# A change to a kernel

A Trainium2 kernel in raw Bass. Each change is traced through the code before it is run; then its result is given, and at the end why.

## The inputs

The reference program's inputs, by name, type and shape:

~~~text
L0_attn_a_x: float32 [16, 512, 256]
L0_attn_a_in_proj_w: float32 [256, 1024]
L0_attn_a_in_proj_b: float32 [1024]
L0_attn_a_conv_w: float32 [512, 1, 4]
L0_attn_a_conv_b: float32 [512]
L0_attn_a_x_proj_w: float32 [512, 544]
L0_attn_a_x_proj_b: float32 [544]
L0_attn_a_dt_proj_w: float32 [16, 512]
L0_attn_a_dt_proj_b: float32 [512]
L0_attn_a_D: float32 [512]
L0_attn_a_out_proj_w: float32 [512, 256]
L0_attn_a_out_proj_b: float32 [256]
L0_attn_b_w_q: float32 [256, 256]
L0_attn_b_w_k: float32 [256, 256]
L0_attn_b_w_v: float32 [256, 256]
L0_ffn_Wr: float32 [256, 8]
L0_ffn_W1: float32 [8, 256, 1024]
L0_ffn_b1: float32 [8, 1024]
L0_ffn_W2: float32 [8, 1024, 256]
L0_ffn_b2: float32 [8, 256]
~~~

## The kernel

This version passes the check below. Parts that the changes do not touch are left out, as marked.

~~~python
from contextlib import ExitStack
import numpy as np
import concourse.bass as bass
from concourse import mybir
ACT = mybir.ActivationFunctionType
ALU = mybir.AluOpType
AX = mybir.AxisListType
F32 = mybir.dt.float32
BF16 = mybir.dt.bfloat16
F32R = mybir.dt.float32r
U32 = mybir.dt.uint32
P = 128
B, T, C = 16, 512, 256
NT, NC = T // P, C // P
DI, NS, DC = 512, 16, 4
ND = DI // P
E, H, K = 8, 1024, 2
NH = H // P
CAP = int(T / E * 1.25)
HALF = B // 2
ROWS = HALF * CAP
NR = ROWS // P
SLOTS = 2 * E * ROWS
EPS = 1e-5
FAR = float(2 * SLOTS)
# ... lines 26 to 30 left out
DEEP = 4
ADDED = (5, 9, 17, 18, 19, 20, 21, 22, 23, 26, 27)
XW = DI + 48
class Count:
    def __init__(self, sem, per, ahead=0):
        self.sem, self.per, self.ahead = sem, per, ahead
    def grant(self, eng):
        eng.sem_inc(self.sem, self.per * self.ahead)
    def at(self, row, n):
        value = (row + self.ahead) * self.per + n
        return max(value, 0) if isinstance(value, int) else value
LOGITS = 1
MASK = LOGITS + 2 * NT + 2
# ... lines 44 to 53 stand in the diff
        self.below, self.e8 = sb("r_below", [P, NT, 8]), sb("r_e8", [P, NT, 8])
        self.esum, self.einv = sb("r_esum", [P, NT]), sb("r_einv", [P, NT])
        self.prob = sb("r_prob", [P, NT, K])
        self.mpos, self.pos = sb("r_mpos", [P, NT, K, E]), sb("r_pos", [P, NT, K])
        self.keep, self.cpos = sb("r_keep", [P, NT, K]), sb("r_cpos", [P, NT, K])
        self.slot, self.dead = sb("r_slot", [P, NT, K]), sb("r_dead", [P, NT, K])
        self.send = sb("r_send", [P, NT * K], U32)
        self.steps = Count(sem("r_steps"), ROUTE_STEPS)
        self.held = Count(sem("r_held"), 1)
        self.x_mm, self.x_ev = Count(sem("r_x_mm"), NC), Count(sem("r_x_ev"), NC)
        self.l_mm, self.p_mm = Count(sem("r_l_mm"), 1), Count(sem("r_p_mm"), 1)
        self.mask_ready = Count(sem("r_mask_ready"), 1)
        self.below_ready, self.e8_ready = Count(sem("r_below_ready"), 1), Count(sem("r_e8_ready"), 1)
        self.done = Count(sem("r_done"), 1)
        self.pool_held = Count(sem("r_pool_held"), 1)
        self.sent = Count(sem("r_sent"), 16 * NT * K)
class Norm:
    def __init__(self, sb, sem, k, name):
        self.k = k
        self.stats, self.ln = sb(name + "_stats", [P, NT, 6]), sb(name + "_ln", [P, 6, NT])
        self.steps = Count(sem(name + "_steps"), NT + 6)
        self.rstd_ready = Count(sem(name + "_rstd_ready"), 1)
        self.ready = Count(sem(name + "_ready"), NT)
def norm_stats(dve, n, x, row):
    done = n.steps
# ... lines 79 to 84 left out
    dve.tensor_tensor(diff, me, mo, ALU.subtract).then_inc(done.sem, 1)
    dve.scalar_tensor_tensor(sq, m2e, C * EPS, m2o, ALU.add, ALU.add).then_inc(done.sem, 1)
# ... lines 87 to 90 left out
    dve.scalar_tensor_tensor(var, sq, 1.0 / C, diff, ALU.mult, ALU.add).then_inc(done.sem, 1)
def norm_rstd(pool, n, row):
    pool.wait_ge(n.steps.sem, n.steps.at(row, NT + 6))
    pool.tensor_tensor(n.ln[:, 5, :], n.ln[:, 4, :], n.k.minus_half[:], ALU.pow).then_inc(n.rstd_ready.sem, 1)
def norm_apply(dve, n, x, xn, row):
    dve.wait_ge(n.rstd_ready.sem, n.rstd_ready.at(row, 1))
# ... lines 97 to 109 stand in the diff
    act.wait_ge(r.l_mm.sem, r.l_mm.at(row - 1, 1))
    act.activation(r.xnT[:, k, :], r.xbanks[k], ACT.Copy).then_inc(r.x_ev.sem, 1)
def route_logits(pe, r, row):
    pe.wait_ge(r.x_ev.sem, r.x_ev.at(row, NC))
    pe.wait_ge(r.done.sem, r.done.at(row - 1, 1))
    for j in range(NT):
        for k in range(NC):
            mm = pe.matmul(r.lbank[:, j * E:(j + 1) * E], r.xnT[:, k, j * P:(j + 1) * P], r.k.w_router[:, k, :],
                           start=(k == 0), stop=(k == NC - 1))
    mm.then_inc(r.l_mm.sem, 1)
def route_best(dve, r, row):
    done = r.steps
    dve.wait_ge(r.l_mm.sem, r.l_mm.at(row, 1))
    dve.tensor_copy(r.logits[:], r.lbank[:, 0:NT * E].rearrange("p (j e) -> p j e", e=E)).then_inc(done.sem, 1)
# ... lines 124 to 132 left out
    dve.tensor_tensor(r.below[:], r.best[:], r.best[:, :, 0:1].to_broadcast([P, NT, 8]),
                      ALU.subtract).then_inc(r.below_ready.sem, 1)
# ... lines 135 to 145 left out
def route_places(pe, r, row):
    pe.wait_ge(r.mask_ready.sem, r.mask_ready.at(row, 1))
    for j in range(NT):
        for i in range(j + 1):
            mm = pe.matmul(r.pbank[:, j * E:(j + 1) * E], r.k.ones[:] if i < j else r.k.earlier[:], r.maskb[:, i, :],
                           start=(i == 0), stop=(i == j))
    mm.then_inc(r.p_mm.sem, 1)
def route_slots(dve, r, row):
    done = r.steps
# ... lines 155 to 159 left out
    places = r.pbank[:, 0:NT * E].rearrange("p (j e) -> p j e", e=E).unsqueeze(2).to_broadcast([P, NT, K, E])
# ... lines 161 to 172 left out
    base = r.k.row_base[:, bass.ds(row, 1)].unsqueeze(2).to_broadcast([P, NT, K])
    dve.wait_ge(done.sem, done.at(row, PLACES + 6))
    dve.tensor_tensor(r.slot[:], r.slot[:], base, ALU.add).then_inc(done.sem, 1)
    share = r.k.share[:, bass.ds(row, 1), :].rearrange("p a (j k) -> p (a j) k", k=K)
    fetch = r.k.fetch[:, bass.ds(row, 1), :].rearrange("p a (j k) -> p (a j) k", k=K)
    dve.tensor_tensor(share, r.prob[:], r.keep[:], ALU.mult).then_inc(done.sem, 1)
    dve.wait_ge(done.sem, done.at(row, PLACES + 7))
# ... lines 180 to 191 stand in the diff
def columns(ap):
    return ap.rearrange("(m p) -> p m", p=P)
def build_kit(nc, ctx, w):
    k = Kit()
    def sb(name, shape, dt=F32):
        return ctx.enter_context(nc.sbuf_tensor(name, shape, dt))
    def sem(name):
        return ctx.enter_context(nc.semaphore(name))
    k.ident, k.identb = sb("ident", [P, P]), sb("identb", [P, P], BF16)
    k.earlier, k.ones = sb("earlier", [P, P], BF16), sb("ones", [P, P], BF16)
    k.future = sb("future", [P, T], BF16)
# ... lines 203 to 206 left out
    k.share, k.fetch = sb("share", [P, B, NT * K]), sb("fetch", [P, B, NT * K], U32)
    k.zero = sb("zero", [P, 4 * C])
    def dram(name, shape):
        return nc.dram_tensor(name, shape, F32, kind="Internal").ap()
    k.slots, k.results = dram("slots", (SLOTS, C)), dram("results", (SLOTS, C))
    k.x1, k.x3 = dram("x_after_mamba", (B, T, C)), dram("x_after_attention", (B, T, C))
    k.b_rows = dram("b_rows", (2, NS, T))
    made, shaped, loaded = sem("made"), sem("shaped"), sem("kit_loaded")
    with nc.Block() as block:
        @block.gpsimd
        def _(pool):
            for t, v in ((k.ident, 0.0), (k.identb, 0.0), (k.earlier, 0.0), (k.ones, 1.0), (k.future, 0.0),
# ... lines 219 to 221 left out
            for t in (k.ident, k.identb):
                pool.affine_select(out=t[:], in_=t[:], compare_op=ALU.not_equal, fill=1.0, base=0,
# ... lines 224 to 234 left out
        def _(sp):
            sp.dma_start(k.w_router[:], w["Wr"].rearrange("(k p) e -> p k e", p=P)).then_inc(loaded, 16)
            for turn in range(2 * E):
                sp.dma_start(k.b1[:, turn, :], columns(w["b1"][turn % E])).then_inc(loaded, 16)
            sp.wait_ge(loaded, 16 * (1 + 2 * E))
    return k
def mamba_phase(nc, k, w):
    with ExitStack() as ctx:
        def sb(name, shape, dt=F32):
            return ctx.enter_context(nc.sbuf_tensor(name, shape, dt))
        def sem(name):
            return ctx.enter_context(nc.semaphore(name))
# ... lines 247 to 251 left out
        xt, xnT = sb("xt", [P, NT, C]), sb("xnT", [P, NC, T])
        norm = Norm(sb, sem, k, "norm")
# ... lines 254 to 261 left out
        ys = ctx.enter_context(nc.psum_tensor("ys", [P, ND, T], F32))
        ring = ctx.enter_context(nc.psum_tensor("ring", [P, 2, T], F32))
        ob = ctx.enter_context(nc.psum_tensor("ob", [P, 2, T], F32))
        tail_of_xc = xc[:, :, DC - 1:]
        r = Router(sb, sem, k, [ob[:, 0, :], ob[:, 1, :]], ob[:, 0, :], ob[:, 1, :])
        loaded, cleared, dt_cleared, halved = sem("loaded"), sem("cleared"), sem("dt_cleared"), sem("halved")
        bias_one, zeroed = sem("bias_one"), sem("zeroed")
        x_ld, x1_ld, x1_st = Count(sem("x_ld"), 16), Count(sem("x1_ld"), 16), Count(sem("x1_st"), 16)
# ... lines 270 to 272 left out
        TJ, IJ, SJ = 0, NC, NC + ND
        DJ = SJ + 2
        UJ = [SJ + 1] + [DJ + ND + m for m in range(ND - 1)]
# ... lines 276 to 290 left out
        def load_consts(sp):
            ws = [(w_in[:], w["in_proj_w"].rearrange("(k p) n -> p k n", p=P)),
# ... lines 293 to 300 left out
            for dst, src in ws:
                sp.dma_start(dst, src).then_inc(loaded, 16)
            sp.wait_ge(dt_cleared, 1)
            sp.dma_start(w_dt[0:NS, :], w["dt_proj_w"]).then_inc(loaded, 16)
            sp.dma_start(w_dt[NS:NS + 1, :], w["dt_proj_b"].rearrange("(a n) -> a n", a=1)).then_inc(loaded, 16)
            sp.wait_ge(bias_one, 2)
            sp.dma_start(b_db[0:NS, :], w["x_proj_b"][0:NS].rearrange("(n a) -> n a", a=1)).then_inc(loaded, 16)
            sp.dma_start(b_db[32:48, :], w["x_proj_b"][NS:2 * NS].rearrange("(n a) -> n a", a=1)).then_inc(loaded, 16)
        def load_x(sp, row):
            sp.wait_ge(job_mm.sem, job_mm.at(row - 1, TJ + NC))
            sp.dma_start(xt[:], w["x"][row].rearrange("(j p) c -> p j c", p=P)).then_inc(x_ld.sem, 16)
        def load_x1(sp, row):
            sp.wait_ge(r.norm.ready.sem, r.norm.ready.at(row - 1, NT))
# ... lines 314 to 340 left out
        def input_step(pool, row, par, s):
            g, dt, part = step_of(s)
# ... lines 343 to 349 left out
        def turned(act, row, par, c):
            act.wait_ge(job_mm.sem, job_mm.at(row, TJ + c + 1))
            act.activation(xnT[:, c, :], ring[:, (par + TJ + c) % 2, :], ACT.Copy).then_inc(job_ev.sem, 1)
# ... lines 353 to 400 left out
        def decay_step(act, row, par, s):
            g, dt, part = step_of(s)
# ... lines 403 to 463 left out
        def turn(pe, row, par, c):
            bank = job_bank(pe, row, par, TJ + c)
            pe.wait_ge(norm.ready.sem, norm.ready.at(row, NT))
            for j in range(NT):
                mm = pe.transpose(bank[:, j * P:(j + 1) * P], xt[:, j, c * P:(c + 1) * P], k.ident[:])
            mm.then_inc(job_mm.sem, 1)
        def in_proj(pe, row, par, job, m):
            bank = job_bank(pe, row, par, job)
            pe.wait_ge(job_ev.sem, job_ev.at(row, TJ + NC))
            for c in range(NC):
                mm = pe.matmul(bank, w_in[:, c, m * P:(m + 1) * P], xnT[:, c, :], start=(c == 0), stop=(c == NC - 1))
            mm.then_inc(job_mm.sem, 1)
        def x_proj_small(pe, row, par, half):
            bank = job_bank(pe, row, par, SJ) if half == 0 else ring[:, (par + SJ) % 2, :]
            pe.wait_ge(xc_ready.sem, xc_ready.at(row, (half + 1) * ND // 2))
            for d in range(half * ND // 2, (half + 1) * ND // 2):
                mm = pe.matmul(bank[0:48, :], w_x[:, d, DI:], hx[:, d, :], start=(d == 0), stop=(d == ND - 1))
            if half == 1:
                mm.then_inc(job_mm.sem, 1)
        def x_proj(pe, row, par, m, half):
            bank = job_bank(pe, row, par, UJ[m]) if half == 0 else ring[:, (par + UJ[m]) % 2, :]
            for d in range(half * ND // 2, (half + 1) * ND // 2):
                mm = pe.matmul(bank, w_x[:, d, m * P:(m + 1) * P], hx[:, d, :], start=(d == 0), stop=(d == ND - 1))
            if half == 1:
                mm.then_inc(job_mm.sem, 1)
        def dt_proj(pe, row, par, m):
            bank = job_bank(pe, row, par, DJ + m)
            pe.wait_ge(job_ev.sem, job_ev.at(row, SJ + 1))
            pe.matmul(bank, w_dt[:, m * P:(m + 1) * P], db[0:32, :], start=True, stop=True).then_inc(job_mm.sem, 1)
        def sum_step(pe, row, s):
            g, dt, part = step_of(s)
# ... lines 495 to 501 left out
            for i in range(terms):
                mm = pe.matmul(ys[:, dt, :], k.ident[:], hs[:, s % DEEP, i, :], start=(g == 0 and part == 0 and i == 0),
                               stop=(g == NG - 1 and part == GN // SN - 1 and i == terms - 1))
            mm.then_inc(summed.sem, 1)
        def out_proj(pe, row, par, j):
# ... lines 507 to 510 left out
            for d in range(ND):
                mm = pe.matmul(ob[:, h, q * C:(q + 1) * C], sz[:, par, d, j * P:(j + 1) * P], w_out[:, d, :],
# ... lines 513 to 523 left out
        def is_row(row, n):
            return isinstance(row, int) and row == n
# ... lines 526 to 529 left out
        with nc.Block() as block:
# ... lines 531 to 637 left out
            def _(dve):
                dve.wait_ge(loaded, 16 * CONSTS)
# ... lines 640 to 644 left out
                def first_part(row, par, s):
                    if s == 0:
                        dve.wait_ge(x_ld.sem, x_ld.at(row, 16))
# ... lines 648 to 698 left out
            def _(pe):
                pe.wait_ge(loaded, 16 * CONSTS)
# ... lines 701 to 719 left out
                def one_row(row, par):
                    for s in range(STEPS):
# ... lines 722 to 724 left out
                        if not first(row):
# ... lines 726 to 728 left out
                            if s == 21:
                                for c in range(NC):
                                    route_transpose(pe, r, row - 1, c)
# ... lines 732 to 740 left out
                for c in range(NC):
                    route_transpose(pe, r, B - 1, c)
                route_logits(pe, r, B - 1)
                route_places(pe, r, B - 1)
class Mixer:
    def __init__(self, sb, sem, name, k, copies, ahead, first=0):
        self.k, self.copies, self.first = k, copies, first
        self.index = sb(name + "_index", [P, copies, NT * K], U32)
        self.got, self.share = sb(name + "_got", [P, copies, NT * K, C]), sb(name + "_share", [P, NT * K])
        self.index_ready = Count(sem(name + "_index_ready"), 1)
# ... lines 751 to 778 stand in the diff
            return ctx.enter_context(nc.sbuf_tensor(f"{name}_{n}", shape, dt))
        def sem(n):
            return ctx.enter_context(nc.semaphore(f"{name}_{n}"))
        TURNS = 2 * E
        HN = 2
        HW = ROWS // HN
        TJ = 3
        WP = 4
        HB = 4
        w1, w2 = sb("w1", [P, 2, NC, H]), sb("w2", [P, NH, C])
        w1_hi, w1_lo = (sb(n, [P, 2, NC, H], F32R) for n in ("w1_hi", "w1_lo"))
        w2_hi, w2_lo = (sb(n, [P, 2, NH, C], F32R) for n in ("w2_hi", "w2_lo"))
        b1, b2 = sb("b1", [P, 2, NH]), sb("b2", [P, 2, C])
        rows = sb("rows", [P, 2, NR, C])
# ... lines 793 to 795 left out
        y = sb("y", [P, 2, NR, C])
        tbank = ctx.enter_context(nc.psum_tensor(name + "_tbank", [P, 2, 512], F32))
        hbank = ctx.enter_context(nc.psum_tensor(name + "_hbank", [P, 4, 512], F32))
        ybank = ctx.enter_context(nc.psum_tensor(name + "_ybank", [P, 2, 512], F32))
        if out is not None:
            xa, xo = sb("xa", [P, 2, NT, C]), sb("xo", [P, 2, NT, C])
            mixer = Mixer(sb, sem, "mix", k, 1, 1)
            x_ld = [Count(sem(f"x_ld{i}"), 16) for i in range(2)]
            xo_st = [Count(sem(f"xo_st{i}"), 16, ahead=1) for i in range(2)]
        w1_loaded, w2_loaded = [Count(sem(f"w1_loaded{i}"), 16) for i in range(2)], Count(sem("w2_loaded"), 16)
        loaded = [Count(sem(f"loaded{i}"), 32) for i in range(2)]
        w_hi, w_lo = Count(sem("w_hi"), 2 * WP), Count(sem("w_lo"), 2 * WP, ahead=2)
        stored, y_free = Count(sem("stored"), 16), Count(sem("y_free"), 1)
        b1_ready = Count(sem("b1_ready"), 1)
        t_mm, t_hi, t_lo = Count(sem("t_mm"), TJ), Count(sem("t_hi"), TJ), Count(sem("t_lo"), TJ, ahead=1)
# ... lines 811 to 813 left out
        def load(sp, turn, par, e):
            sp.wait_ge(w_lo.sem, w_lo.at(turn - 2, WP))
            sp.dma_start(w1[:, par], w["W1"][e].rearrange("(k p) h -> p k h", p=P)).then_inc(w1_loaded[par].sem, 16)
            sp.wait_ge(y_ev.sem, y_ev.at(turn - 2, NR))
            for dst, src in ((rows[:, par], k.slots[bass.ds(turn * ROWS, ROWS)].rearrange("(r p) c -> p r c", p=P)),
                             (b2[:, par], w["b2"][e].partition_broadcast(P))):
                sp.dma_start(dst, src).then_inc(loaded[par].sem, 16)
            sp.wait_ge(w_lo.sem, w_lo.at(turn - 1, 2 * WP))
# ... lines 822 to 828 left out
        def weight_high(act, turn, pair, par, piece):
            if piece == 0:
                act.wait_ge(w1_loaded[par].sem, w1_loaded[par].at(pair, 16))
            elif piece == WP:
                act.wait_ge(w2_loaded.sem, w2_loaded.at(turn, 16))
            act.wait_ge(y_mm.sem, y_mm.at(turn - 2, NR))
            full, high, low = weight_piece(piece, par)
            act.activation(high, full, ACT.Copy).then_inc(w_hi.sem, 1)
        def weight_low(pool, turn, par, piece):
            pool.wait_ge(w_hi.sem, w_hi.at(turn, piece + 1))
            full, high, low = weight_piece(piece, par)
            pool.tensor_tensor(low, full, high.bitcast(F32), ALU.subtract).then_inc(w_lo.sem, 1)
        def turn_rows(pe, turn, pair, par, jobs):
            if 0 in jobs:
                pe.wait_ge(loaded[par].sem, loaded[par].at(pair, 32))
            for job in jobs:
                if job < 2:
                    pe.wait_ge(t_lo.sem, t_lo.at(turn - 1, TJ - job))
                    for r in range(4):
                        mm = pe.transpose(tbank[:, job, r * P:(r + 1) * P], rows[:, par, r, job * P:(job + 1) * P],
                                          k.ident[:])
                else:
                    pe.wait_ge(t_lo.sem, t_lo.at(turn, 1))
                    for c in range(NC):
                        mm = pe.transpose(tbank[:, 0, c * P:(c + 1) * P], rows[:, par, 4, c * P:(c + 1) * P], k.ident[:])
                mm.then_inc(t_mm.sem, 1)
# ... lines 855 to 858 left out
        def turned_high(act, turn, jobs=range(TJ)):
            for job in jobs:
                act.wait_ge(t_mm.sem, t_mm.at(turn, job + 1))
                high, bank = turned_part(rowsT_hi, job)
                act.activation(high, bank, ACT.Copy).then_inc(t_hi.sem, 1)
        def turned_low(dve, turn, jobs=range(TJ)):
            for job in jobs:
                dve.wait_ge(t_hi.sem, t_hi.at(turn, job + 1))
                high, bank = turned_part(rowsT_hi, job)
                low, bank = turned_part(rowsT_lo, job)
                dve.tensor_tensor(low, bank, high.bitcast(F32), ALU.subtract).then_inc(t_lo.sem, 1)
        def first_product(pe, turn, par):
            for m in range(NH):
                for n in range(HN):
                    job = m * HN + n
                    if job == 0:
                        pe.wait_ge(t_lo.sem, t_lo.at(turn, TJ))
                        pe.wait_ge(w_lo.sem, w_lo.at(turn, WP))
                    pe.wait_ge(h_ev.sem, h_ev.at(turn, job - 3))
                    for c in range(NC):
                        ws, rs = slice(m * P, (m + 1) * P), slice(n * HW, (n + 1) * HW)
                        pe.matmul(hbank[:, job % 4, 0:HW], w1_hi[:, par, c, ws], rowsT_hi[:, c, rs], start=(c == 0), stop=False)
                        pe.matmul(hbank[:, job % 4, 0:HW], w1_hi[:, par, c, ws], rowsT_lo[:, c, rs], start=False, stop=False)
                        mm = pe.matmul(hbank[:, job % 4, 0:HW], w1_lo[:, par, c, ws], rowsT_hi[:, c, rs], start=False,
                                       stop=(c == NC - 1))
                    mm.then_inc(h_mm.sem, 1)
# ... lines 885 to 891 left out
        def split_hidden(dve, turn, m):
# ... lines 893 to 895 left out
            dve.tensor_tensor(hT_lo[:, m, :], h[:, m % HB, :], hT_hi[:, m, :].bitcast(F32),
                              ALU.subtract).then_inc(h_lo.sem, 1)
        def second_product(pe, turn, par, parts):
            if 0 in parts:
                pe.wait_ge(w_lo.sem, w_lo.at(turn, 2 * WP))
            for r in parts:
                pe.wait_ge(y_ev.sem, y_ev.at(turn, r - 1))
                for m in range(NH):
                    if r == 0:
                        pe.wait_ge(h_lo.sem, h_lo.at(turn, m + 1))
                    bank, rs = ybank[:, (par + r) % 2, 0:C], slice(r * P, (r + 1) * P)
                    pe.matmul(bank, hT_hi[:, m, rs], w2_hi[:, par, m, :], start=(m == 0), stop=False)
                    pe.matmul(bank, hT_hi[:, m, rs], w2_lo[:, par, m, :], start=False, stop=False)
                    mm = pe.matmul(bank, hT_lo[:, m, rs], w2_hi[:, par, m, :], start=False, stop=(m == NH - 1))
# ... lines 910 to 923 left out
        def load_x(sp, row, nth, par):
            sp.wait_ge(mixer.steps.sem, mixer.steps.at(row - 2, 1 + NT * K))
            sp.dma_start(xa[:, par], k.x3[bass.ds(row, 1)].rearrange("a (j p) c -> p (a j) c", p=P)).then_inc(x_ld[par].sem, 16)
        def mix_row(dve, row, nth, par):
            dve.wait_ge(x_ld[par].sem, x_ld[par].at(nth, 16))
            dve.wait_ge(xo_st[par].sem, xo_st[par].at(nth - 1, 16))
            mix(dve, mixer, row, row, 0, xa[:, par], xo[:, par])
        def store_row(sp, row, par):
            sp.wait_ge(mixer.steps.sem, mixer.steps.at(row, 1 + NT * K))
            sp.dma_start(out[bass.ds(row, 1)].rearrange("a (j p) c -> p (a j) c", p=P), xo[:, par]).then_inc(xo_st[par].sem, 16)
# ... lines 934 to 946 left out
        with nc.Block() as block:
# ... lines 948 to 984 left out
            def _(act):
# ... lines 986 to 991 left out
                def one_turn(turn, next_pair, par, row):
                    act.activation(b1[:, par, :], k.b1[:, bass.ds(turn, 1), :].rearrange("p a m -> p (a m)"),
                                   ACT.Copy).then_inc(b1_ready.sem, 1)
# ... lines 995 to 1003 left out
            def _(dve):
# ... lines 1005 to 1010 left out
                def one_turn(turn, next_pair, par, row):
                    for m in range(NH):
                        split_hidden(dve, turn, m)
                    if not last(turn):
                        turned_low(dve, turn + 1, range(TJ - 1))
                    second_bias(dve, turn, par, range(2))
                    if not last(turn):
                        turned_low(dve, turn + 1, range(TJ - 1, TJ))
# ... lines 1019 to 1023 left out
            def _(pool):
                w_lo.grant(pool)
                for piece in range(2 * WP):
                    weight_low(pool, 0, 0, piece)
                def one_turn(turn, next_pair, par, row):
                    if not last(turn):
                        for piece in range(WP):
                            weight_low(pool, turn + 1, 1 - par, piece)
                    if mixes(row):
                        pool.wait_ge(stored.sem, stored.at(turn - 1, 16))
                        mix_fetch(pool, mixer, row, row, 0)
                    if not last(turn):
                        for piece in range(WP, 2 * WP):
                            weight_low(pool, turn + 1, 1 - par, piece)
# ... lines 1038 to 1040 left out
def attention_phase(nc, k, w):
    with ExitStack() as ctx:
        def sb(name, shape, dt=F32):
            return ctx.enter_context(nc.sbuf_tensor("a_" + name, shape, dt))
        def sem(name):
            return ctx.enter_context(nc.semaphore("a_" + name))
# ... lines 1047 to 1053 stand in the diff
        total, inverse = sb("total", [P, NT]), sb("inverse", [P, NT])
        x3 = sb("x3", [P, NT, C])
        ring = ctx.enter_context(nc.psum_tensor("a_ring", [P, 2, T], F32))
# ... lines 1057 to 1082 stand in the diff
            dve.wait_ge(max_ready.sem, max_ready.at(row, 2 * i + 1))
            dve.tensor_scalar(bias[:, i:i + 1], top[:, i:i + 1], -GAMMA, None, ALU.mult).then_inc(max_ready.sem, 1)
        def add_attention(dve, row, par, i):
            dve.wait_ge(exp_ready.sem, exp_ready.at(row, i + 1))
            dve.reciprocal(inverse[:, i:i + 1], total[:, i:i + 1]).then_inc(inv_ready.sem, 1)
            dve.wait_ge(inv_ready.sem, inv_ready.at(row, i + 1))
            dve.wait_ge(x3_st.sem, x3_st.at(row - 1, 16))
            dve.wait_ge(o_mm.sem, o_mm.at(row, i + 1))
            dve.scalar_tensor_tensor(x3[:, i, :], obank[:, i % 2, 0:C], inverse[:, i:i + 1], x2[:, par, i, :],
                                     ALU.mult, ALU.add).then_inc(x3_ready.sem, 1)
        def probs_turned(act, row, i):
# ... lines 1094 to 1097 left out
                act.wait_ge(o_mm.sem, o_mm.at(row, i - 1))
            act.activation(prT[:, i % 2, 0:(i + 1) * P], tbank[:, i % 2, 0:(i + 1) * P], ACT.Copy).then_inc(p_ev.sem, 1)
        def qkv_copy(act, row, job):
            act.wait_ge(qkv_mm.sem, qkv_mm.at(row, job + 1))
# ... lines 1102 to 1110 stand in the diff
                act.wait_ge(p_mm.sem, p_mm.at(row - 1, i + 3))
            else:
                act.wait_ge(p_mm.sem, p_mm.at(row, i - 1))
            act.wait_ge(x3_ready.sem, x3_ready.at(row - 1, NT))
            act.activation(pr[:, i % 2, 0:(i + 1) * P], sbank[:, i % 2, 0:(i + 1) * P], ACT.Exp, bias=bias[:, i:i + 1],
                           scale=GAMMA, accum_out=total[:, i:i + 1]).then_inc(exp_ready.sem, 1)
        def bank_of(job):
            return job % 2 if job < 2 * NC else 1
        def qkv(pe, row, job):
            if job < 2:
                pe.wait_ge(t_ev.sem, t_ev.at(row, NC))
            else:
                pe.wait_ge(qkv_ev.sem, qkv_ev.at(row, job if job > 2 * NC else job - 1))
# ... lines 1124 to 1140 stand in the diff
                pe.wait_ge(qkv_ev.sem, qkv_ev.at(row, 2 * NC))
            if i < 2:
                pe.wait_ge(exp_ready.sem, exp_ready.at(row - 1, i + 3))
            else:
                pe.wait_ge(exp_ready.sem, exp_ready.at(row, i - 1))
            bank = sbank[:, i % 2, :]
            pe.matmul(bank[:, 0:(i + 1) * P], k.identb[:], k.future[:, T - (i + 1) * P:], start=True, stop=False)
            for c in range(NC):
                mm = pe.matmul(bank[:, 0:(i + 1) * P], qT[:, c, i * P:(i + 1) * P], kT[:, c, 0:(i + 1) * P], start=False,
                               stop=(c == NC - 1))
            mm.then_inc(s_mm.sem, 1)
        def turn(pe, row, c):
            pe.wait_ge(norm.ready.sem, norm.ready.at(row, NT))
            pe.wait_ge(qkv_ev.sem, qkv_ev.at(row - 1, QKV))
            if c == 0:
                pe.wait_ge(r.steps.sem, r.steps.at(row - 2, PLACES))
            for j in range(NT):
                mm = pe.transpose(ring[:, c, j * P:(j + 1) * P], xn[:, j, c * P:(c + 1) * P], k.ident[:])
            mm.then_inc(t_mm.sem, 1)
        def turn_probs(pe, row, i):
# ... lines 1161 to 1165 left out
            for j in range(i + 1):
                mm = pe.transpose(tbank[:, i % 2, j * P:(j + 1) * P], pr[:, i % 2, j * P:(j + 1) * P], k.ident[:])
            mm.then_inc(p_mm.sem, 1)
        def values(pe, row, i):
# ... lines 1170 to 1176 left out
            for j in range(i + 1):
                mm = pe.matmul(obank[:, i % 2, 0:C], prT[:, i % 2, j * P:(j + 1) * P], v[:, j, :], start=(j == 0),
                               stop=(j == i))
            mm.then_inc(o_mm.sem, 1)
# ... lines 1181 to 1188 left out
        def is_row(row, n):
            return isinstance(row, int) and row == n
        with nc.Block() as block:
            @block.sync
            def _(sp):
                load_x(sp, 0)
                for t, n in ((wq, "w_q"), (wk, "w_k"), (wv, "w_v")):
                    sp.dma_start(t[:], w[n].rearrange("(k p) n -> p k n", p=P)).then_inc(loaded, 16)
                load_x(sp, 1)
                def one_row(row, par):
                    if not (is_row(row, B - 2) or is_row(row, B - 1)):
# ... lines 1200 to 1202 left out
                sp.wait_ge(x3_st.sem, x3_st.at(B - 1, 16))
            @block.gpsimd
            def _(pool):
                mix_fetch(pool, mixer, 0, 0, 0)
# ... lines 1207 to 1228 stand in the diff
                    probs(act, row, 0)
                    probs(act, row, 1)
                    qkv_copy(act, row, 2 * NC)
                    if not is_row(row, 0):
# ... lines 1233 to 1235 left out
                    qkv_copy(act, row, 2 * NC + 1)
                    probs_turned(act, row, 1)
                    probs_turned(act, row, 2)
                    probs(act, row, 3)
# ... lines 1240 to 1246 stand in the diff
                        route_turned(act, r, row, c)
                rows(act, one_row)
                route_exp(act, r, B - 1)
            @block.vector
# ... lines 1251 to 1280 stand in the diff
            @block.tensor
# ... lines 1282 to 1288 stand in the diff
                    scores(pe, row, 0)
                    scores(pe, row, 1)
                    if not is_row(row, 0):
                        route_logits(pe, r, row - 1)
                    qkv(pe, row, 2 * NC)
                    if not is_row(row, 0):
# ... lines 1295 to 1305 left out
                    if not is_row(row, B - 1):
# ... lines 1307 to 1309 left out
                    if not is_row(row, B - 1):
                        for job in range(2 * NC):
                            qkv(pe, row + 1, job)
                    for c in range(NC):
                        if is_row(row, B - 1):
# ... lines 1315 to 1321 stand in the diff
def combine_phase(nc, k, out):
    with ExitStack() as ctx:
        def sb(name, shape, dt=F32):
            return ctx.enter_context(nc.sbuf_tensor("c_" + name, shape, dt))
        def sem(name):
            return ctx.enter_context(nc.semaphore("c_" + name))
        xa, xo = sb("xa", [P, 2, NT, C]), sb("xo", [P, 2, NT, C])
        mixer = Mixer(sb, sem, "mix", k, 2, 2, first=HALF)
        x_ld = [Count(sem(f"x_ld{i}"), 16) for i in range(2)]
        stored = [Count(sem(f"stored{i}"), 16, ahead=1) for i in range(2)]
        with nc.Block() as block:
            @block.sync
            def _(sp):
                with sp.Fori(0, HALF // 2) as pair:
                    for par in range(2):
                        turn = 2 * pair + par
                        sp.wait_ge(mixer.steps.sem, mixer.steps.at(turn - 2, 1 + NT * K))
                        sp.dma_start(xa[:, par], k.x3[bass.ds(turn + HALF, 1)].rearrange("a (j p) c -> p (a j) c", p=P)) \
                            .then_inc(x_ld[par].sem, 16)
            @block.gpsimd
            def _(pool):
                with pool.Fori(0, HALF // 2) as pair:
                    for par in range(2):
                        mix_fetch(pool, mixer, 2 * pair + par + HALF, pair, par)
            @block.vector
            def _(dve):
                mixer.steps.grant(dve)
                with dve.Fori(0, HALF // 2) as pair:
                    for par in range(2):
                        dve.wait_ge(x_ld[par].sem, x_ld[par].at(pair, 16))
# ... lines 1352 to 1354 left out
            def _(act):
                for par in range(2):
                    stored[par].grant(act)
                with act.Fori(0, HALF // 2) as pair:
                    for par in range(2):
                        turn = 2 * pair + par
                        act.wait_ge(mixer.steps.sem, mixer.steps.at(turn, 1 + NT * K))
# ... lines 1362 to 1392 left out
~~~

## The check

Each version is built for the chip and then run in the instruction-level simulator with its race detector on. The run must end, and the outputs must be finite and agree with the reference within bounds. A version can fail by a data race, a semaphore race, a deadlock, NaN or inf, wrong values, a read of memory that it has not written, or a refusal by the build. The simulator fills memory that was never written with NaN and refuses most reads of bytes that still belong to an earlier tile. The race detector takes semaphore waits and drains, with what follows from them, as order. Queue order serves between TensorE's matmuls and transposes, except in the row-tile case below; on another engine it does not order a compute instruction's write after an earlier compute instruction's read, whatever the distance. It also counts as data races, when nothing orders them, two engines on one PSUM bank and 32-partition quadrant, reads included; two matmuls from different row tiles of one tiling mode into one bank and quadrant; and two Pool instructions in which different Q7 cores both read or both write the same 16 partitions, the cores being counted from each operand's start partition. A wait on an engine's compute instruction covers its earlier compute instructions. Most reads of SBUF or PSUM bytes last written under another tensor's name are refused, padding included.

## Change 1, to the kernel above

~~~diff
--- before.py
+++ after.py
@@ -44,10 +44,11 @@
 PLACES = MASK + 3
 ROUTE_STEPS = PLACES + 9
 class Router:
-    def __init__(self, sb, sem, k, xbanks, lbank, pbank):
+    def __init__(self, sb, sem, k, xbanks, lbank, pbank, copies=1):
+        self.copies = copies
         self.k, self.xbanks, self.lbank, self.pbank = k, xbanks, lbank, pbank
         self.norm = Norm(sb, sem, k, "r_norm")
-        self.xn, self.xnT = sb("r_xn", [P, NT, C]), sb("r_xnT", [P, NC, T])
+        self.xn, self.xnT = sb("r_xn", [P, copies, NT, C]), sb("r_xnT", [P, NC, T])
         self.logits, self.best = sb("r_logits", [P, NT, E]), sb("r_best", [P, NT, 8])
         self.which, self.whichf = sb("r_which", [P, NT, 8], U32), sb("r_whichf", [P, NT, K])
         self.mask, self.maskb = sb("r_mask", [P, NT, K, E]), sb("r_maskb", [P, NT, E], BF16)
@@ -97,13 +98,13 @@
     for j in range(NT):
         dve.tensor_scalar(xn[:, j, :], x[:, j, :], n.ln[:, 3, j:j + 1], n.ln[:, 5, j:j + 1],
                           ALU.subtract, ALU.mult).then_inc(n.ready.sem, 1)
-def route_norm(dve, r, x, row):
-    dve.wait_ge(r.sent.sem, r.sent.at(row - 1, 16 * NT * K))
-    norm_apply(dve, r.norm, x, r.xn, row)
-def route_transpose(pe, r, row, k):
+def route_norm(dve, r, x, row, copy=0):
+    dve.wait_ge(r.sent.sem, r.sent.at(row - r.copies, 16 * NT * K))
+    norm_apply(dve, r.norm, x, r.xn[:, copy], row)
+def route_transpose(pe, r, row, k, copy=0):
     pe.wait_ge(r.norm.ready.sem, r.norm.ready.at(row, NT))
     for j in range(NT):
-        mm = pe.transpose(r.xbanks[k][:, j * P:(j + 1) * P], r.xn[:, j, k * P:(k + 1) * P], r.k.ident[:])
+        mm = pe.transpose(r.xbanks[k][:, j * P:(j + 1) * P], r.xn[:, copy, j, k * P:(k + 1) * P], r.k.ident[:])
     mm.then_inc(r.x_mm.sem, 1)
 def route_turned(act, r, row, k):
     act.wait_ge(r.x_mm.sem, r.x_mm.at(row, k + 1))
@@ -180,12 +181,12 @@
     dve.tensor_copy(fetch, r.slot[:]).then_inc(done.sem, 1)
     dve.tensor_tensor(r.send[:].rearrange("p (j k) -> p j k", k=K), r.slot[:], r.dead[:],
                       ALU.add).then_inc(r.done.sem, 1)
-def route_send(pool, r, row, n):
+def route_send(pool, r, row, n, copy=0):
     if n == 0:
         pool.wait_ge(r.done.sem, r.done.at(row, 1))
         pool.sem_inc(r.pool_held.sem, 1)
     pool.indirect_dma_start(
-        r.k.slots, bass.IndirectOffsetOnAxis(ap=r.send[:, n:n + 1], axis=0), r.xn[:, n // K, :], None,
+        r.k.slots, bass.IndirectOffsetOnAxis(ap=r.send[:, n:n + 1], axis=0), r.xn[:, copy, n // K, :], None,
         bounds_check=SLOTS - 1, oob_is_err=False).then_inc(r.sent.sem, 16)
 class Kit:
     pass
@@ -751,28 +752,36 @@
         self.pool_held = sem(name + "_pool_held")
         self.fetched = [Count(sem(f"{name}_fetched{i}"), 16 * NT * K) for i in range(copies)]
         self.steps = Count(sem(name + "_steps"), 1 + NT * K, ahead)
-def mix_fetch(pool, x, row, nth, copy):
+def mix_fetch(pool, x, row, nth, copy, parts=range(NT * K)):
     turn = row - x.first
+    if 0 in parts:
+        mix_index(pool, x, row, turn, copy)
+    for s in parts:
+        pool.indirect_dma_start(x.got[:, copy, s, :], None, x.k.results,
+                                bass.IndirectOffsetOnAxis(ap=x.index[:, copy, s:s + 1], axis=0),
+                                bounds_check=SLOTS - 1, oob_is_err=False).then_inc(x.fetched[copy].sem, 16)
+def mix_index(pool, x, row, turn, copy):
     pool.wait_ge(x.steps.sem, x.steps.at(turn - x.copies, 1 + NT * K))
     pool.tensor_copy(x.index[:, copy, :], x.k.fetch[:, bass.ds(row, 1), :].rearrange("p a s -> p (a s)")) \
         .then_inc(x.index_ready.sem, 1)
     pool.wait_ge(x.index_ready.sem, x.index_ready.at(turn, 1))
     pool.sem_inc(x.pool_held, 1)
-    for s in range(NT * K):
-        pool.indirect_dma_start(x.got[:, copy, s, :], None, x.k.results,
-                                bass.IndirectOffsetOnAxis(ap=x.index[:, copy, s:s + 1], axis=0),
-                                bounds_check=SLOTS - 1, oob_is_err=False).then_inc(x.fetched[copy].sem, 16)
-def mix(dve, x, row, nth, copy, base, out):
+def mix(dve, x, row, nth, copy, base, out, choices=range(K)):
     done, turn = x.steps, row - x.first
-    dve.tensor_copy(x.share[:], x.k.share[:, bass.ds(row, 1), :].rearrange("p a s -> p (a s)")).then_inc(done.sem, 1)
-    dve.wait_ge(x.fetched[copy].sem, x.fetched[copy].at(nth, 16 * NT * K))
-    for kk in range(K):
+    if 0 in choices:
+        mix_shares(dve, x, row, nth, copy)
+    for kk in choices:
         dve.wait_ge(done.sem, done.at(turn, 1 + kk * NT))
         for j in range(NT):
             at = j * K + kk
             dve.scalar_tensor_tensor(out[:, j, :], x.got[:, copy, at, :], x.share[:, at:at + 1],
                                      (base if kk == 0 else out)[:, j, :], ALU.mult, ALU.add).then_inc(done.sem, 1)
-    dve.wait_ge(done.sem, done.at(turn, 1 + NT * K))
+    if K - 1 in choices:
+        dve.wait_ge(done.sem, done.at(turn, 1 + NT * K))
+def mix_shares(dve, x, row, nth, copy):
+    done = x.steps
+    dve.tensor_copy(x.share[:], x.k.share[:, bass.ds(row, 1), :].rearrange("p a s -> p (a s)")).then_inc(done.sem, 1)
+    dve.wait_ge(x.fetched[copy].sem, x.fetched[copy].at(nth, 16 * NT * K))
 def experts_phase(nc, k, w, name, out=None):
     with ExitStack() as ctx:
         def sb(n, shape, dt=F32):
@@ -1047,7 +1056,9 @@
         GAMMA = 1.0 / float(np.sqrt(np.float32(C)))
         wq, wk, wv = (sb(n, [P, NC, C]) for n in ("wq", "wk", "wv"))
         xa, x2 = sb("xa", [P, NT, C]), sb("x2", [P, 2, NT, C])
-        xn, xnT = sb("xn", [P, NT, C]), sb("xnT", [P, NC, T])
+        wq_hi, wk_hi, wv_hi, wq_lo, wk_lo, wv_lo = (sb(n, [P, NC, C], F32R) for n in (
+            "wq_hi", "wk_hi", "wv_hi", "wq_lo", "wk_lo", "wv_lo"))
+        xn, xnT_hi, xnT_lo = sb("xn", [P, NT, C]), sb("xnT_hi", [P, NC, T], F32R), sb("xnT_lo", [P, NC, T], F32R)
         qT, kT, v = sb("qT", [P, NC, T]), sb("kT", [P, NC, T]), sb("v", [P, NT, C])
         top, bias = sb("top", [P, NT]), sb("bias", [P, NT])
         pr, prT = sb("pr", [P, 2, T]), sb("prT", [P, 2, T])
@@ -1057,26 +1068,29 @@
         sbank = ctx.enter_context(nc.psum_tensor("a_sbank", [P, 2, T], F32))
         tbank = ctx.enter_context(nc.psum_tensor("a_tbank", [P, 2, T], F32))
         obank = ctx.enter_context(nc.psum_tensor("a_obank", [P, 2, T], F32))
-        r = Router(sb, sem, k, [ring[:, 0, :], ring[:, 1, :]], ring[:, 0, :], ring[:, 0, P:])
+        r = Router(sb, sem, k, [ring[:, 0, :], ring[:, 1, :]], ring[:, 0, :], ring[:, 0, P:], copies=2)
         mixer = Mixer(sb, sem, "mix", k, 1, 0)
         norm = Norm(sb, sem, k, "norm")
         loaded = sem("loaded")
         x_ld, x3_st = Count(sem("x_ld"), 16), Count(sem("x3_st"), 16)
-        t_mm, t_ev = Count(sem("t_mm"), NC), Count(sem("t_ev"), NC)
+        w_hi, w_lo = sem("w_hi"), sem("w_lo")
+        t_mm, t_hi, t_ev = Count(sem("t_mm"), NC), Count(sem("t_hi"), NC), Count(sem("t_ev"), NC)
         QKV = 6
         qkv_mm, qkv_ev = Count(sem("qkv_mm"), QKV), Count(sem("qkv_ev"), QKV)
         s_mm, max_ready, exp_ready = Count(sem("s_mm"), NT), Count(sem("max_ready"), 2 * NT), Count(sem("exp_ready"), NT)
         p_mm, p_ev = Count(sem("p_mm"), NT), Count(sem("p_ev"), NT)
         o_mm, inv_ready, x3_ready = Count(sem("o_mm"), NT), Count(sem("inv_ready"), NT), Count(sem("x3_ready"), NT)
+        SENDS_FIRST, FETCH_FIRST = 5, 4
         def load_x(sp, row):
             sp.wait_ge(mixer.steps.sem, mixer.steps.at(row - 1, 1 + NT * K))
             sp.dma_start(xa[:], k.x1[row].rearrange("(j p) c -> p j c", p=P)).then_inc(x_ld.sem, 16)
         def store_x3(sp, row):
             sp.wait_ge(x3_ready.sem, x3_ready.at(row, NT))
             sp.dma_start(k.x3[row].rearrange("(j p) c -> p j c", p=P), x3[:]).then_inc(x3_st.sem, 16)
-        def add_ffn(dve, row, par):
-            dve.wait_ge(x_ld.sem, x_ld.at(row, 16))
-            mix(dve, mixer, row, row, 0, xa, x2[:, par])
+        def add_ffn(dve, row, par, choices=range(K)):
+            if 0 in choices:
+                dve.wait_ge(x_ld.sem, x_ld.at(row, 16))
+            mix(dve, mixer, row, row, 0, xa, x2[:, par], choices)
         def row_max(dve, row, i):
             dve.wait_ge(s_mm.sem, s_mm.at(row, i + 1))
             dve.tensor_reduce(top[:, i:i + 1], sbank[:, i % 2, 0:(i + 1) * P], AX.X, ALU.max).then_inc(max_ready.sem, 1)
@@ -1102,9 +1116,18 @@
             dst = (qT[:, job, :] if job < NC else kT[:, job - NC, :] if job < 2 * NC
                    else v[:, 2 * (job - 2 * NC):2 * (job - 2 * NC) + 2, :].rearrange("p j c -> p (j c)"))
             act.activation(dst, ring[:, bank_of(job), :], ACT.Copy).then_inc(qkv_ev.sem, 1)
-        def turned(act, row, c):
+        def weight_high(act, nth, w_hi_tile, w_tile):
+            act.wait_ge(loaded, 48)
+            act.activation(w_hi_tile[:], w_tile[:], ACT.Copy).then_inc(w_hi, 1)
+        def weight_low(dve, nth, w_lo_tile, w_hi_tile, w_tile):
+            dve.wait_ge(w_hi, nth + 1)
+            dve.tensor_tensor(w_lo_tile[:], w_tile[:], w_hi_tile[:].bitcast(F32), ALU.subtract).then_inc(w_lo, 1)
+        def turned_high(act, row, c):
             act.wait_ge(t_mm.sem, t_mm.at(row, c + 1))
-            act.activation(xnT[:, c, :], ring[:, c, :], ACT.Copy).then_inc(t_ev.sem, 1)
+            act.activation(xnT_hi[:, c, :], ring[:, c, :], ACT.Copy).then_inc(t_hi.sem, 1)
+        def turned_low(dve, row, c):
+            dve.wait_ge(t_hi.sem, t_hi.at(row, c + 1))
+            dve.tensor_tensor(xnT_lo[:, c, :], ring[:, c, :], xnT_hi[:, c, :].bitcast(F32), ALU.subtract).then_inc(t_ev.sem, 1)
         def probs(act, row, i):
             act.wait_ge(max_ready.sem, max_ready.at(row, 2 * (i + 1)))
             if i < 2:
@@ -1124,17 +1147,22 @@
             if job == 2 * NC:
                 pe.wait_ge(qkv_ev.sem, qkv_ev.at(row, job))
                 pe.wait_ge(r.x_ev.sem, r.x_ev.at(row - 1, NC))
+            bank = ring[:, bank_of(job), :]
             if job < 2 * NC:
-                wt, m = (wq, wk)[job // NC], job % NC
+                w_hi, w_lo, m = ((wq_hi, wq_lo), (wk_hi, wk_lo))[job // NC] + (job % NC,)
                 for c in range(NC):
-                    mm = pe.matmul(ring[:, bank_of(job), :], wt[:, c, m * P:(m + 1) * P], xnT[:, c, :], start=(c == 0),
-                                   stop=(c == NC - 1))
+                    ws = slice(m * P, (m + 1) * P)
+                    pe.matmul(bank, w_hi[:, c, ws], xnT_hi[:, c, :], start=(c == 0), stop=False)
+                    pe.matmul(bank, w_hi[:, c, ws], xnT_lo[:, c, :], start=False, stop=False)
+                    mm = pe.matmul(bank, w_lo[:, c, ws], xnT_hi[:, c, :], start=False, stop=(c == NC - 1))
             else:
                 for q in range(2):
-                    j = 2 * (job - 2 * NC) + q
+                    ts = slice((2 * (job - 2 * NC) + q) * P, (2 * (job - 2 * NC) + q + 1) * P)
                     for c in range(NC):
-                        mm = pe.matmul(ring[:, bank_of(job), q * C:(q + 1) * C], xnT[:, c, j * P:(j + 1) * P], wv[:, c, :],
-                                       start=(c == 0), stop=(c == NC - 1))
+                        part = bank[:, q * C:(q + 1) * C]
+                        pe.matmul(part, xnT_hi[:, c, ts], wv_hi[:, c, :], start=(c == 0), stop=False)
+                        pe.matmul(part, xnT_hi[:, c, ts], wv_lo[:, c, :], start=False, stop=False)
+                        mm = pe.matmul(part, xnT_lo[:, c, ts], wv_hi[:, c, :], start=False, stop=(c == NC - 1))
             mm.then_inc(qkv_mm.sem, 1)
         def scores(pe, row, i):
             if i == 0:
@@ -1207,22 +1235,27 @@
                 norm_rstd(pool, norm, 0)
                 mix_fetch(pool, mixer, 1, 1, 0)
                 def one_row(row, par):
-                    if not (is_row(row, B - 2) or is_row(row, B - 1)):
-                        mix_fetch(pool, mixer, row + 2, row + 2, 0)
-                    if not is_row(row, B - 1):
-                        norm_rstd(pool, norm, row + 1)
-                    if not is_row(row, 0):
-                        for n in range(NT * K):
-                            route_send(pool, r, row - 1, n)
+                    for n in range(NT * K):
+                        if n == SENDS_FIRST and not is_row(row, B - 1):
+                            norm_rstd(pool, norm, row + 1)
+                        if not is_row(row, 0):
+                            route_send(pool, r, row - 1, n, 1 - par)
+                    fetches = not (is_row(row, B - 2) or is_row(row, B - 1))
+                    if fetches:
+                        mix_fetch(pool, mixer, row + 2, row + 2, 0, range(FETCH_FIRST))
                     norm_rstd(pool, r.norm, row)
+                    if fetches:
+                        mix_fetch(pool, mixer, row + 2, row + 2, 0, range(FETCH_FIRST, NT * K))
                 rows(pool, one_row)
                 for n in range(NT * K):
-                    route_send(pool, r, B - 1, n)
+                    route_send(pool, r, B - 1, n, 1)
                 pool.wait_ge(r.sent.sem, r.sent.at(B - 1, 16 * NT * K))
             @block.scalar
             def _(act):
+                for nth, tiles in enumerate(((wq_hi, wq), (wk_hi, wk), (wv_hi, wv))):
+                    weight_high(act, nth, *tiles)
                 for c in range(NC):
-                    turned(act, 0, c)
+                    turned_high(act, 0, c)
                 for job in range(2 * NC):
                     qkv_copy(act, 0, job)
                 def one_row(row, par):
@@ -1240,7 +1273,7 @@
                     probs_turned(act, row, 3)
                     if not is_row(row, B - 1):
                         for c in range(NC):
-                            turned(act, row + 1, c)
+                            turned_high(act, row + 1, c)
                         for job in range(2 * NC):
                             qkv_copy(act, row + 1, job)
                     for c in range(NC):
@@ -1251,30 +1284,39 @@
             def _(dve):
                 add_ffn(dve, 0, 0)
                 norm_stats(dve, norm, x2[:, 0], 0)
+                for nth, tiles in enumerate(((wq_lo, wq_hi, wq), (wk_lo, wk_hi, wk), (wv_lo, wv_hi, wv))):
+                    weight_low(dve, nth, *tiles)
                 norm_apply(dve, norm, x2[:, 0], xn, 0)
-                add_ffn(dve, 1, 1)
+                for c in range(NC):
+                    turned_low(dve, 0, c)
                 def one_row(row, par):
                     row_max(dve, row, 0)
                     row_max(dve, row, 1)
                     if not is_row(row, 0):
                         route_best(dve, r, row - 1)
+                    if not is_row(row, B - 1):
+                        add_ffn(dve, row + 1, 1 - par, range(1))
                     if not is_row(row, 0):
                         route_slots(dve, r, row - 1)
                     row_max(dve, row, 2)
                     add_attention(dve, row, par, 0)
                     if not is_row(row, B - 1):
+                        add_ffn(dve, row + 1, 1 - par, range(1, K))
+                    row_max(dve, row, 3)
+                    if not is_row(row, B - 1):
                         norm_stats(dve, norm, x2[:, 1 - par], row + 1)
-                    row_max(dve, row, 3)
+                    add_attention(dve, row, par, 1)
                     if not is_row(row, B - 1):
                         dve.wait_ge(t_mm.sem, t_mm.at(row, NC))
                         norm_apply(dve, norm, x2[:, 1 - par], xn, row + 1)
-                    for i in range(1, NT):
-                        add_attention(dve, row, par, i)
+                    add_attention(dve, row, par, 2)
+                    if not is_row(row, B - 1):
+                        for c in range(NC):
+                            turned_low(dve, row + 1, c)
+                    add_attention(dve, row, par, 3)
                     dve.wait_ge(x3_ready.sem, x3_ready.at(row, NT))
                     norm_stats(dve, r.norm, x3, row)
-                    route_norm(dve, r, x3, row)
-                    if not (is_row(row, B - 2) or is_row(row, B - 1)):
-                        add_ffn(dve, row + 2, par)
+                    route_norm(dve, r, x3, row, par)
                 rows(dve, one_row)
                 route_best(dve, r, B - 1)
                 route_slots(dve, r, B - 1)
@@ -1282,7 +1324,7 @@
             def _(pe):
                 for c in range(NC):
                     turn(pe, 0, c)
-                pe.wait_ge(loaded, 48)
+                pe.wait_ge(w_lo, 3)
                 for job in range(2 * NC):
                     qkv(pe, 0, job)
                 def one_row(row, par):
@@ -1315,7 +1357,7 @@
                             pe.wait_ge(r.steps.sem, r.steps.at(row - 1, PLACES))
                         else:
                             pe.wait_ge(qkv_ev.sem, qkv_ev.at(row + 1, 2 * NC - 1 + c))
-                        route_transpose(pe, r, row, c)
+                        route_transpose(pe, r, row, c, par)
                 rows(pe, one_row)
                 route_logits(pe, r, B - 1)
                 route_places(pe, r, B - 1)
~~~

### Trace

1. The hunks in order.
   - `Router` gains `copies`; `r.xn` becomes `[P, copies, NT, C]`.
   - `route_norm` waits on `r.sent` at `row - r.copies` and writes one copy; `route_transpose` and `route_send` index a copy.
   - `mix_fetch` takes `parts`, with `mix_index` split off. `mix` takes `choices`, with `mix_shares` split off.
   - Attention gains F32R tiles for the q, k, v weights and for `xnT`, the semaphores `w_hi`, `w_lo` and `t_hi`, and `copies=2`.
   - `turned_high` (ACT) and `turned_low` (DVE) replace `turned`; `qkv` issues three products per term.
   - Pool order: sends with `norm_rstd` at n = 5, then fetch parts 0-3, then `r.norm` rstd, then parts 4-7.
   - DVE order: `add_ffn(row + 1)` now runs inside row `row`, in halves. PE waits for `w_lo >= 3` and passes `par`.

2. Shapes and callers. The other router keeps copies = 1 and copy 0, so `row - 1` stays in its wait. In attention the copy is `par`; sends of `row - 1` use `1 - par`, and the last row, 15, uses 1. These agree.

3. Are the weight splits written before use? ACT waits `loaded >= 48` and writes each high tile. DVE waits `w_hi >= nth + 1` and writes the low one. PE waits `w_lo >= 3`, which covers all six tiles. In `qkv` the names `w_hi, w_lo, m` are locals of that function, so the outer semaphores survive. The tuple sum gives three values. SBUF grows by 12 KiB of weights, 4 KiB of `xnT` and 4 KiB of `r.xn`; the large printed attention tiles come to roughly 100 KiB, far from the limit.

4. Ring banks. `turned_high(c)` reads bank c after `t_mm`; `turned_low(c)` reads it after `t_hi >= c + 1`. ACT on bank 1 beside DVE on bank 0 is no conflict. `qkv` jobs 0 and 1 wait `t_ev` at NC, now incremented by DVE after both reads. `turned_high` of the next row overwrites `xnT_hi` only after `t_mm`, which follows the old `qkv` matmuls on PE. `xnT_lo` is covered the same way. The product groups are sequential, each with its own start. This place closes.

5. Can the new DVE order hang? Row 0: fetch 1 needs `mixer.steps` 9, given by `add_ffn(0)`. DVE runs both halves of `add_ffn(1)`, `row_max` 3 and `norm_stats(1)`; Pool at n = 5 then gives rstd 1. Pool next fetches parts 0-3 of row 2, whose wait on steps 18 is already met, then gives `r.norm` rstd 0, then parts 4-7. In row 1, DVE waits for all eight fetches before `route_slots(0)`, and Pool's sends of row 0 wait for `route_slots(0)`. The fetches were queued earlier, so no cycle shows there. `turned_low` comes before `add_attention` 3; part of the PE order around it is left out, but nothing printed closes a cycle.

6. DVE overwrites. `add_ffn(row + 1)` writes `x2[:, 1 - par]`, last read by `add_attention(row - 1)`. The wait `x3_ready.at(row, NT)` in the previous row covers it. The earlier `norm_apply` reads are covered through `norm.ready`, `t_mm`, `t_hi` and the wait in `turned_low`. `x.share` is rewritten after the final wait of the last mix. The second half starts with the wait at 1 + NT. `got` is refilled only after steps of the previous row reach 9. All closed.

7. Does `r.xn` with two copies keep its release? `route_norm` of row 2 waits `r.sent` at row 0, value 128, then rewrites copy 0. Sends of row 1 read copy 1 and increment the same `r.sent`. They are issued once `r.done` of row 1 is set by `route_slots(1)`, in DVE row 2, before `route_norm(2)`. So the wait for 128 runs while up to 256 can be posted.

8. Must the sends of row 0 have landed before those of row 1 are issued? Formerly `route_norm(1)` waited `r.sent.at(0, 128)`, and `r.done` of row 1 followed on DVE. Now `route_norm(1)` waits at row -1, value 0. `rstd_ready` shows only that Pool has issued the sends. The fetch of row 2, queued after the sends of row 0, is awaited by `add_ffn(2)` on its own semaphore. The Trainium skill's DMA page says completion is not FIFO per issuing engine. It also warns that two DMAs in flight on one semaphore can let the later one fill the earlier one's count. No printed wait on `r.sent` orders the increments of row 0 before those of row 1.

9. Middle and last rows. Row 8 waits for 896, the total of rows 0-6, while row 7 may be posting towards 1024. Row 15 waits for 1792 while row 14 may be posting, and there no fetch stands between at all. The mixer keeps `fetched` one per copy, and the combine phase keeps `x_ld` and `stored` one per parity; the router's `sent` is single with two copies.

10. `r.send` is still one buffer. `route_slots(1)` rewrites it with no printed wait on `r.sent` for the sends of row 0. If the index column is read when Pool makes descriptors, `rstd_ready` orders that read; if it counts until DMA completion, this may be a data race. Some lines of `route_slots` are left out, and a wait on `r.sent` there would close both this and step 8. The old `route_norm` wait made such a line unnecessary.

11. Weighing. The splits, bank uses and mix halves close. The open place is `r.sent` at `row - 2`, which increments of row `row - 1` can meet before the older sends finish. That holds on the printed lines in row 15. The `r.send` overwrite is second, as it depends on when the index is read. The forecast is a semaphore race on `r.sent`, with doubt left for the unseen lines.

Verdict before the run: it fails with a semaphore race (chance of passing: 31 in 100).

### Result

The version failed with a data race.

~~~text
RaceCondition: Single-core race (core 0)
WRITE(a_r_send) without proper synchronization with prior op READ(a_r_send) that updates a_r_sent to 1680, but this WRITE only waited on a_r_sent >= 1664.
Prior Instruction I-10840 :  PL DMACopy out=[dt.float32@slots_set:[[256, 10240], [1, 256]]] in=[dt.float32@a_r_xn_set+1024:[[2048, 128], [1, 256]], dt.uint32@a_r_send_set:[[8, 128], [1, 1]], R[Pool_val_10239_10838]] queue=qPoolDynamic mode=Copy oob_is_err=False cce_op=AluOpType.bypass single_packet=False ant_dge_precooked=False  update:S[a_r_sent]+=16
Current Instruction I-12341 : DVE TensorTensor out=[dt.uint32@a_r_send_set:[[8, 128], [1, 8]]] in=[dt.float32@a_r_slot_set:[[8, 128], [1, 8]], dt.float32@a_r_dead_set:[[8, 128], [1, 8]]] op=AluOpType.add  update:S[a_r_done]++1
~~~

## Trying a fix

Step 10 found it. `route_slots(14)` rewrites `a_r_send` after `route_norm(14)` waited only for 13 * 128 = 1664; row 13's first send brings `a_r_sent` to 1680. The write must await row 13's full 1792; a wait there also orders step 8's increments.

~~~diff
--- before.py
+++ after.py
@@ -180,4 +180,5 @@
     dve.wait_ge(done.sem, done.at(row, PLACES + 7))
     dve.tensor_copy(fetch, r.slot[:]).then_inc(done.sem, 1)
+    dve.wait_ge(r.sent.sem, r.sent.at(row - 1, 16 * NT * K))
     dve.tensor_tensor(r.send[:].rearrange("p (j k) -> p j k", k=K), r.slot[:], r.dead[:],
                       ALU.add).then_inc(r.done.sem, 1)
~~~

The wait covers all eight sends of the previous row before the index write, and `r.done` then orders the next sends behind those increments. Pool issues the awaited sends one row earlier, before its later fetches, so no cycle shows. With one copy the wait repeats what `route_norm` already ensures. No count or space changes. The remaining risk is another fault in rows 14 or 15, or in left-out lines, that this race hid. Chance of passing: 88 in 100.

The patched version passed the check.

The run confirms that the added wait clears the reported race and uncovers no other; the patched version was not run on a chip. The patch cures the fault and keeps both copies of `r.xn`. Where no fetch awaited by then follows the previous row's sends, it gives up their overlap with DVE's work from the write of `r.send` in `route_slots` to the `route_norm` of the next row. Two copies of `r.send`, with a `sent` semaphore for each, would be another mend, which no run tested.

## Why change 1 failed

The rule, from the message, is that an indirect DMA's read of its index lasts, for the detector, until a wait or a drain orders it. Before the change, `route_norm` waited for the sends of `row - 1`, ahead of the next `route_slots`; `row - r.copies` fits only the doubled tile.

Harm on a chip is unclear: `rstd_ready` follows the sends on Pool, and the Trainium skill's DMA page has Q7 cores compute the descriptors. Not run.

The trace in hindsight. Step 10 reached the reported pair and then left it conditional; step 11 ranked it second. The printed order favours it: the write of `r.send` in `route_slots` itself carries the `r.done` increment that lets the same row's sends go out, so the overwrite precedes any of that row's increments on `r.sent`.

Step 8 also named the wrong fetch. Pool queues the fetch of row 2 in its row 0, before the sends of row 0. The fetch queued after those sends is that of row 3, which `add_ffn(3)` awaits in DVE's row 2, before `route_slots(1)`.

A fetch queued behind a row's sends can order their index reads. From Pool's row B - 2 on no fetch follows, since `fetches` is false there, and the message reports the sends of row 13. The reason why earlier rows went unreported is not settled by the run.

The run printed a data race only, before row 15's wait for 1792, so it leaves the semaphore hazard of row 15 in step 9 undecided. In the patched version it is closed: a row sends only after all of the row before has landed, so its increments follow those that the wait counted. The counts 128, 896 and 1792 are right.

To carry over. When a wait is relaxed because one buffer was doubled, list every other buffer that the same wait released, here the index tile of an indirect DMA, and check that each one's next write is still ordered by the waits that remain.
